# A change to a kernel

A Trainium2 kernel in raw Bass. Each change is traced through the code before it is run; then its result is given, and at the end why.

## The inputs

From the reference program:

~~~python
kernel_name = 'mk_recurrent_d1_jaxref_r8_f6d5a3'
~~~

The reference program's inputs, by name, type and shape:

~~~text
L0_attn_x: float32 [4, 256, 512]
L0_attn_codes_attn: int32 [4, 512, 512]
L0_attn_scales_attn: float32 [4, 512, 8]
L0_attn_codes_gu: int32 [2, 1792, 512]
L0_attn_scales_gu: float32 [2, 1792, 8]
L0_attn_codes_down: int32 [512, 1792]
L0_attn_scales_down: float32 [512, 28]
L0_attn_lora_A_h: float32 [6, 16, 512]
L0_attn_lora_A_down: float32 [16, 1792]
L0_attn_lora_B_attn: float32 [4, 512, 16]
L0_attn_lora_B_gu: float32 [2, 1792, 16]
L0_attn_lora_B_down: float32 [512, 16]
L0_ffn_w1: float32 [1792, 512]
L0_ffn_mean_w1: float32 [1792, 512]
L0_ffn_w2: float32 [512, 1792]
L0_ffn_mean_w2: float32 [512, 1792]
L0_ffn_w3: float32 [1792, 512]
L0_ffn_mean_w3: float32 [1792, 512]
~~~

## The kernel

This version passes the check below. Parts that the changes do not touch are left out, as marked.

~~~python
import concourse.bass as bass
from concourse import mybir
from contextlib import ExitStack
P = 128
TOKENS, HID, INTER, RANK = 1024, 512, 1792, 16
BLOCK = 64
EPS = 1e-5
CHUNKS = INTER // P
HC = HID // P
TT = TOKENS // P
HALF = TOKENS // 2
TRIO = 3 * HID
GATE, UP, DOWN = 0, 1, 2
HI, LO = 0, 1
PASSES = [(HI, HI), (HI, LO), (LO, HI)]
FIRST = 4
UNITS = 3 * FIRST
SCAN_TILES = 5
SCAN_W, SCAN_MEAN = 5, 3
SIGN_SLOTS = 2
POOL_SCAN = [7, 8, 9, 10, 11, 12, 13, 14]
DVE_SUMS = [3, 4, 5, 6, 7, 8, 9, 10, 11, 12, 13, 14]
SUMS = SCAN_TILES + FIRST
GROUPS = [(0, 1, 2), (3, 4, 5), (6, 7, 8), (9, 10, 11), (12, 13),
          (14, 15), (16, 17, 18), (19, 20, 21), (22, 23, 24), (25, 26, 27)]
LAST = len(GROUPS) - 1
FFN_GROUPS = 5
H_SLOTS = 4
DN_SLOTS = 6
Y_SLOTS = 4
ROWS3 = 96
B0 = CHUNKS
NF4_STEP = 0.30380725860595703
NF4_START = -3.5571088790893555
NF4_RAMPS = [
    (-0.14346742630004883, 2.0353081226348877, 1.8810608386993408),
    (-0.04986381530761719, 0.6367983818054199, 0.5173912048339844),
    (-0.01675271987915039, 0.19196128845214844, 0.11900568008422852),
    (-0.008541107177734375, 0.08733153343200684, 0.03021693229675293),
    (-0.0056018829345703125, 0.048647403717041016, 0.009434223175048828),
]
UNIT_STEP = 0.3038071095943451
UNIT_START = -11.7084379196167
UNIT_RAMPS = [
    (-0.4722309112548828, 6.699328422546387, 6.191615104675293),
    (-0.16413021087646484, 2.096066474914551, 1.7030296325683594),
    (-0.05514240264892578, 0.6318511962890625, 0.39171504974365234),
    (-0.02811431884765625, 0.2874641418457031, 0.09946346282958984),
    (-0.018438339233398438, 0.16012096405029297, 0.031052589416503906),
]
RAMPS = len(NF4_RAMPS)
STAGES = ["D0", 4, 5, 6, "D1", 7, 8, 9, "D2", 10, 11, 12, "D3", 13, "X", "D4", "T", 14, 15, 16, "D5", 17, 18, 19, "D6",
          20, 21, 22, "D7", 23, 24, 25, "D8", 26, 27, "D9"]
BEFORE = dict(zip(STAGES[1:], STAGES))
SPLIT_IN = {"D0": 4, 4: 5, 5: 6, "D1": 7, 7: 8, 8: 9, "D2": 10, 10: 11, 11: 12, "D3": 13, "D4": 14, 14: 15, 15: 16,
            "D5": 17, 17: 18, 18: 19, "D6": 20, 20: 21, 21: 22, "D7": 23, 23: 24, 24: 25, "D8": 26, 26: 27}
ATTN_COUNT = {"D0": (0, 3), 4: (0, 3), 5: (0, 2), 6: (0, 4), "D1": (0, 4), 7: (0, 3), 8: (0, 2), 9: (0, 4),
              "D2": (0, 4), 10: (0, 3), 11: (0, 2), 12: (0, 4), "D3": (0, 8), 13: (0, 5)}
NF4_COUNT = {"X": (5, 0), "D4": (0, 4), "T": (0, 1), 14: (0, 3), 15: (2, 2), 16: (0, 4), "D5": (0, 3), 17: (1, 3),
             18: (2, 2), 19: (0, 4), "D6": (0, 5), 20: (0, 3), 21: (1, 3), 22: (0, 4), "D7": (0, 5), 23: (0, 3),
             24: (0, 4), 25: (0, 4), "D8": (0, 2)}
def ranges(counts):
    found, at = {}, 0
    for stage in STAGES:
        first, after = counts.get(stage, (0, 0))
        found[stage] = (range(at, at + first), range(at + first, at + first + after))
        at += first + after
    return found
ATTN_STEPS, NF4_STEPS = ranges(ATTN_COUNT), ranges(NF4_COUNT)
ATTN_SIDE = [(4, 3), ("D1", 0), (7, 0), (7, 2), (8, 0), (8, 2),
             (8, 3), (9, 2), ("D2", 2), ("D2", 5), ("D2", 7), (10, 1),
             (10, 2), (11, 0), (12, 2), ("D3", 0), ("D3", 1), ("D3", 3),
             ("D3", 4), ("D3", 5), (13, 0), (13, 1), (13, 2), (13, 3)]
SIDES = len(ATTN_SIDE)
LORA_SIDE = {}
for stage in STAGES:
    if SPLIT_IN.get(stage, 0) >= B0:
        ahead = BEFORE[stage]
        if ahead == "T":
            LORA_SIDE["D4", 6] = SPLIT_IN[stage]
        else:
            LORA_SIDE[ahead, 7 if ahead == "X" else 3 if type(ahead) is int else 6] = SPLIT_IN[stage]
def scan_on_pool(k):
    return k in POOL_SCAN
def pool_tiles(k):
    return sum(t <= k for t in POOL_SCAN)
def dve_tiles(k):
    return k + 1 - pool_tiles(k)
def dve_sums(k):
    return sum(t <= k for t in DVE_SUMS)
def act_sums(k):
    return k + 1 - dve_sums(k)
def gu_count(k, kind=UP):
    if k < FIRST:
        return FIRST * kind + k + 1
    return 2 * FIRST + k - FIRST + 1
def half_count(k, th):
    return 2 * k + th + 1
def block_kernel(nc, x, xT_in, w_in, mean_in, codes_in, scales_in, codes_attn, scale_qkv_in, scale_o_in,
                 A_qkv_in, B_qkv_in, A_o_in, B_o_in, A_gu_in, B_gu_in, A_down_in, B_down_in, out, sign_kept):
    f32, f32r = mybir.dt.float32, mybir.dt.float32r
    i8, u8 = mybir.dt.int8, mybir.dt.uint8
    ALU, ACT, AX = mybir.AluOpType, mybir.ActivationFunctionType, mybir.AxisListType
    x_v = x.rearrange("b s h -> (b s) h").rearrange("(t p) h -> p t h", p=P)
    xT_v = xT_in.rearrange("(q p) t -> p q t", p=P)
    out_v = out.rearrange("(q p) t -> p q t", p=P)
    ctx = ExitStack()
    with ctx:
        def sb(name, shape, dt=f32):
            return ctx.enter_context(nc.sbuf_tensor(name, shape, dt))
        def sem(name):
            return ctx.enter_context(nc.semaphore(name))
        ramp_bias = sb("ramp_bias", [P, 2, RAMPS])
        abs_sums = sb("abs_sums", [P, 3 * SUMS])
        abs_part = sb("abs_part", [P, 3])
        coeff = sb("coeff", [P, 3])
        scale_qkv = sb("scale_qkv", [P, 4, 3, 8])
        xT = sb("xT", [P, 2, HC, TOKENS], f32r)
        with nc.sbuf_tensor("xn", [P, TT, HID], f32) as xn:
            pass
        y = sb("y", [P, HC, TOKENS])
        with nc.sbuf_tensor("silu_gate", [P, H_SLOTS, 2, TOKENS], f32) as silu_gate:
            pass
        with nc.sbuf_tensor("A_down_raw", [P, 2 * TOKENS], f32) as A_down_raw:
            pass
        with nc.sbuf_tensor("h_slots01", [P, 2, 2, TOKENS], f32), \
                nc.sbuf_tensor("B_gu_raw", [P, 2 * TOKENS], f32) as B_gu_raw, \
                nc.sbuf_tensor("A_gu", [P, 2, HC, ROWS3], f32r) as A_gu, \
                nc.sbuf_tensor("A_gu_raw", [P, HC, ROWS3], f32) as A_gu_raw, \
                nc.sbuf_tensor("B_down_raw", [P, HID], f32) as B_down_raw:
            pass
        h = sb("h", [P, H_SLOTS, 2, TOKENS], f32r)
        gu = sb("gu", [P, 2, 2, 2, HID], f32r)
        with nc.sbuf_tensor("dn_units", [P, FIRST, 2, HID], f32), \
                nc.sbuf_tensor("junk", [P, HID], f32) as junk, \
                nc.sbuf_tensor("ident", [P, P], f32) as ident, \
                nc.sbuf_tensor("ones", [P, P], f32) as ones, \
                nc.sbuf_tensor("stats", [P, TT, 6], f32) as stats, \
                nc.sbuf_tensor("moments", [P, TT, 2], f32) as moments, \
                nc.sbuf_tensor("ln", [P, 5, TT], f32) as ln, \
                nc.sbuf_tensor("inv_std", [P, TT], f32) as inv_std, \
                nc.sbuf_tensor("scale_qkv_raw", [P, 4, 3, 8], f32) as scale_qkv_raw:
            pass
        dn = sb("dn", [P, DN_SLOTS, 2, HID], f32r)
        with nc.sbuf_tensor("base", [P, 2, TRIO], f32) as base, \
                nc.sbuf_tensor("sign", [P, 2, TRIO], i8) as sign, \
                nc.sbuf_tensor("attn_codes", [P, 2, 2, HID], u8) as attn_codes, \
                nc.sbuf_tensor("attn_acc", [P, 2, 2, HID], f32) as attn_acc, \
                nc.sbuf_tensor("attn_ramp", [P, 2, 2, HID], f32) as attn_ramp, \
                nc.sbuf_tensor("scale_o", [P, HID], f32) as scale_o:
            pass
        with nc.sbuf_tensor("acc1", [P, TRIO], f32) as acc1, \
                nc.sbuf_tensor("scale", [P, TRIO], f32) as scale, \
                nc.sbuf_tensor("codes", [P, 2, TRIO], u8) as codes, \
                nc.sbuf_tensor("acc0", [P, TRIO], f32) as acc0, \
                nc.sbuf_tensor("ramp", [P, 2, TRIO], f32) as ramp:
            pass
        with nc.sbuf_tensor("acc1_scale_codes", [P, 2 * TRIO + 2 * TRIO // 4], f32), \
                nc.sbuf_tensor("x_again", [P, HC, TOKENS], f32) as x_again:
            pass
        unit_st = sb("unit_st", [P, 9, 2, HID])
        acc = [acc0, acc1]
        with nc.sbuf_tensor("scan_w", [P, SCAN_W, 2 * HID], f32) as scan_w, \
                nc.sbuf_tensor("scan_mean", [P, SCAN_MEAN, 2 * HID], f32) as scan_mean, \
                nc.sbuf_tensor("sign_st", [P, SIGN_SLOTS, 2 * HID], i8) as sign_st:
            pass
        with nc.sbuf_tensor("attn_raw", [P, 4, HID], f32) as attn_raw, \
                nc.sbuf_tensor("MT_acc", [P, HC, HID], f32) as MT_acc:
            pass
        with nc.sbuf_tensor("y2", [P, HC, TOKENS], f32) as y2:
            pass
        MT = sb("MT", [P, 2, HC, HID], f32r)
        qk_sum = attn_raw[:, 0, :]
        with nc.sbuf_tensor("w_qkv32", [P, 2, HID], f32) as w_qkv32, \
                nc.sbuf_tensor("w_o32", [P, 2, HID], f32) as w_o32:
            pass
        with nc.sbuf_tensor("w_qkv", [P, 2, HID], f32r) as w_qkv, \
                nc.sbuf_tensor("w_o", [P, 2, HID], f32r) as w_o, \
                nc.sbuf_tensor("A_qkv", [P, HID], f32r) as A_qkv, \
                nc.sbuf_tensor("B_qkv_hi", [P, HID], f32r) as B_qkv_hi, \
                nc.sbuf_tensor("B_qkv_lo", [P, HID], f32r) as B_qkv_lo, \
                nc.sbuf_tensor("A_o", [P, HID], f32r) as A_o, \
                nc.sbuf_tensor("B_o", [P, HID], f32r) as B_o:
            pass
        B_gu = sb("B_gu", [P, 2, INTER], f32r)
        T3 = sb("T3", [P, TOKENS], f32r)
        with nc.sbuf_tensor("unit_lr", [P, 2, 2, HID], f32) as unit_lr:
            pass
        A_down = sb("A_down", [P, INTER], f32r)
        B_down = sb("B_down", [P, HID], f32r)
        with nc.sbuf_tensor("unit_end", [P, 2, HID], f32) as unit_end:
            pass
        y_part = sb("y_part", [P, Y_SLOTS, HALF])
        def unit_pair(u):
            return unit_st[:, u] if u < 9 else unit_lr[:, u - 9] if u < 11 else unit_end
        def unit_raw(u):
            return unit_pair(u)[:, 0, :]
        def unit_base(u):
            return unit_pair(u)[:, 1, :]
        def unit_split(u):
            return gu[:, (u % FIRST) // 2, u % 2] if u < 2 * FIRST else dn[:, u - 2 * FIRST]
        def gu_weight(k, kind):
            return gu[:, k // 2, k % 2] if k < FIRST else gu[:, k % 2, kind]
        def weight32(k, first, end):
            return base[:, k % 2, first:end] if k < B0 else acc[k % 2][:, first:end]
        sign_T = dn[:, 0, HI, :]
        def silu_buf(k, th):
            return silu_gate[:, k % H_SLOTS, LO, th * HALF:(th + 1) * HALF]
        def h_part(k, part, th):
            return h[:, k % H_SLOTS, part, th * HALF:(th + 1) * HALF]
        def pb(name):
            return ctx.enter_context(nc.psum_tensor(name, [P, HALF], f32))
        gate_ps = [pb("gate_ps0"), pb("gate_ps1")]
        up_ps = [pb("up_ps0"), pb("up_ps1")]
        down_ps = [pb("down_ps0"), pb("down_ps1"), pb("down_ps2")]
        side_ps = pb("side_ps")
        x_ps = [down_ps[0], down_ps[1], up_ps[0], up_ps[1], gate_ps[0], gate_ps[1], down_ps[2], side_ps]
        early_ps = [down_ps[0], down_ps[1]]
        x1_ps = [down_ps[0], down_ps[1], down_ps[2], side_ps, gate_ps[0], gate_ps[1], up_ps[0], up_ps[1]]
        x_loaded = [sem(f"x_loaded{n}") for n in range(4)]
        const_ready = sem("const_ready")
        ln_step = sem("ln_step")
        root_done = sem("root_done")
        xn_ready = sem("xn_ready")
        xT_tr = sem("xT_tr")
        xT_hi = sem("xT_hi")
        xT_lo = sem("xT_lo")
        scan_w_loaded = [sem(f"scan_w_loaded{n}") for n in range(SCAN_W)]
        scan_mean_loaded = [sem(f"scan_mean_loaded{n}") for n in range(SCAN_MEAN)]
        scan_diff = sem("scan_diff")
        scan_diff_pool = sem("scan_diff_pool")
        scan_sign = sem("scan_sign")
        scan_abs = sem("scan_abs")
        scan_abs_dve = sem("scan_abs_dve")
        sign_stored = [sem(f"sign_stored{n}") for n in range(SIGN_SLOTS)]
        unit_loaded = [sem(f"unit_loaded{u}") for u in range(UNITS)]
        unit_diff_dve = sem("unit_diff_dve")
        unit_diff_pool = sem("unit_diff_pool")
        unit_abs = sem("unit_abs")
        unit_sign = sem("unit_sign")
        unit_made = sem("unit_made")
        early_part = sem("early_part")
        early_gate = sem("early_gate")
        part_ready = sem("part_ready")
        total_ready = sem("total_ready")
        coeff_ready = sem("coeff_ready")
        base_loaded = [sem("base_loaded0"), sem("base_loaded1")]
        sign_loaded = [sem("sign_loaded0"), sem("sign_loaded1")]
        ffn_made = sem("ffn_made")
        gu_hi = sem("gu_hi")
        gu_lo = sem("gu_lo")
        dn_hi = sem("dn_hi")
        dn_lo = sem("dn_lo")
        gate_done = sem("gate_done")
        up_done = sem("up_done")
        silu_done = sem("silu_done")
        h_made = sem("h_made")
        h_hi = sem("h_hi")
        h_lo = sem("h_lo")
        down_done = sem("down_done")
        y_out = sem("y_out")
        y_added = [sem(f"y_added{n}") for n in range(Y_SLOTS)]
        y_silu = sem("y_silu")
        scales_loaded = sem("scales_loaded")
        scales_ready = sem("scales_ready")
        attn_loaded = [sem("attn_loaded0"), sem("attn_loaded1")]
        scale_o_loaded = sem("scale_o_loaded")
        attn_start = sem("attn_start")
        attn_ramped = sem("attn_ramped")
        attn_added = sem("attn_added")
        attn_scaled = sem("attn_scaled")
        attn_sum = sem("attn_sum")
        attn_hi = sem("attn_hi")
        attn_lo = sem("attn_lo")
        attn_raw_loaded = sem("attn_raw_loaded")
        attn_third = sem("attn_third")
# ... lines 277 to 313 left out
        def diff_wait(engine, k):
            if scan_on_pool(k):
                engine.wait_ge(scan_diff_pool, pool_tiles(k))
            else:
                engine.wait_ge(scan_diff, dve_tiles(k))
        def sum_wait(engine, k):
            if act_sums(k):
                engine.wait_ge(scan_abs, act_sums(k))
            if dve_sums(k):
                engine.wait_ge(scan_abs_dve, dve_sums(k))
        def scan_loaded(engine, k):
            engine.wait_ge(scan_w_loaded[k % SCAN_W], 16 * (k // SCAN_W) + 16)
            engine.wait_ge(scan_mean_loaded[k % SCAN_MEAN], 16 * (k // SCAN_MEAN) + 16)
        def tile_slice(t):
            return t % HC, slice(t // HC * HALF, (t // HC + 1) * HALF)
        @block.sync
        def _(sp):
            for n in range(4):
                sp.dma_start(xn[:, 2 * n:2 * n + 2, :], x_v[:, 2 * n:2 * n + 2, :]).then_inc(x_loaded[n], 16)
            def load_scan(k):
                kind, c = k // SCAN_TILES, FIRST + 2 * (k % SCAN_TILES)
                if k >= SCAN_MEAN:
                    diff_wait(sp, k - SCAN_MEAN)
                sp.dma_start(scan_mean[:, k % SCAN_MEAN, :].rearrange("p (c n) -> p c n", c=2),
                             mean_in[c:c + 2, :, kind, :].rearrange("c p n -> p c n")
                             ).then_inc(scan_mean_loaded[k % SCAN_MEAN], 16)
                if k >= SCAN_W:
                    sp.wait_ge(scan_sign, k - SCAN_W + 1)
# ... lines 342 to 345 left out
            def load_unit(u):
                kind, c = u // FIRST, u % FIRST
                sp.dma_start(unit_raw(u), w_in[c, :, kind, :]).then_inc(unit_loaded[u], 16)
                sp.dma_start(unit_base(u), mean_in[c, :, kind, :]).then_inc(unit_loaded[u], 16)
            def load_ffn(k):
# ... lines 351 to 356 left out
                for kind in range(3):
                    tile = SCAN_TILES * kind + (k - FIRST) // 2
                    sp.wait_ge(sign_stored[tile % SIGN_SLOTS], 16 * (tile // SIGN_SLOTS + 1))
                sp.dma_start(sign[:, k % 2, :], sign_kept[k - FIRST]).then_inc(sign_loaded[k % 2], 16)
            def load_attn(a):
# ... lines 362 to 377 left out
            def load_codes(k):
                if k < B0 + 2:
                    sp.wait_ge(ffn_made, 3 * (B0 - FIRST))
                else:
                    sp.wait_ge(nf4_ramped, RAMPS * (k - 1 - B0))
                sp.dma_start(codes[:, k % 2, :], codes_in[k - B0].rearrange("p m n -> p (m n)")
                             ).then_inc(codes_loaded[k % 2], 16)
            def load_scale(k):
                if k == B0:
                    sp.wait_ge(dn_lo, B0)
                    sp.wait_ge(gu_lo, gu_count(B0 - 1))
                else:
                    sp.wait_ge(nf4_scaled, k - B0)
                for part in range(2):
                    sp.dma_start(scale[64 * part:64 * part + 64, :],
                                 scales_in[k - B0, part:part + 1, :].to_broadcast([64, TRIO])).then_inc(scale_loaded, 16)
# ... lines 394 to 460 left out
        def _(pool):
# ... lines 462 to 495 left out
            def unit_subtract(u):
                pool.wait_ge(unit_loaded[u], 32)
                nc.gpsimd.tensor_tensor(unit_raw(u), unit_raw(u), unit_base(u), ALU.subtract
                                        ).then_inc(unit_diff_pool, 1)
            def scan_subtract(k):
                scan_loaded(pool, k)
                nc.gpsimd.tensor_tensor(scan_w[:, k % SCAN_W, :], scan_w[:, k % SCAN_W, :], scan_mean[:, k % SCAN_MEAN, :],
                                        ALU.subtract).then_inc(scan_diff_pool, 1)
            def y_add(g):
                for t in range(TT):
                    q = TT * (g - 1) + t
                    hq, sl = tile_slice(t)
                    pool.wait_ge(y_out, TT * g + t + 1)
                    pool.dma_start((y if g < FFN_GROUPS else y2)[:, hq, sl], y_part[:, q % Y_SLOTS, :], accum_op=ALU.add
                                   ).then_inc(y_added[q % Y_SLOTS], 16)
            for kind in (UP, DOWN):
                for n in range(SCAN_TILES):
                    if scan_on_pool(SCAN_TILES * kind + n):
                        scan_subtract(SCAN_TILES * kind + n)
                    if n > 0:
                        unit_subtract(FIRST * kind + n - 1)
# ... lines 517 to 535 left out
        def _(act):
# ... lines 537 to 539 left out
            def x_high(t):
                act.wait_ge(xT_tr, t + 1)
                nc.scalar.activation(xT[:, HI, :, t * P:(t + 1) * P],
                                     x_ps[t].rearrange("p (c t) -> p c t", c=HC), ACT.Copy).then_inc(xT_hi, 1)
            def scan_signs(k):
                kind, n = k // SCAN_TILES, k % SCAN_TILES
                diff_wait(act, k)
                if k >= SIGN_SLOTS:
                    act.wait_ge(sign_stored[k % SIGN_SLOTS], 16 * (k // SIGN_SLOTS))
                nc.scalar.activation(sign_st[:, k % SIGN_SLOTS, :], scan_w[:, k % SCAN_W, :], ACT.Sign
                                     ).then_inc(scan_sign, 1)
                if k not in DVE_SUMS:
                    nc.scalar.activation(scan_w[:, k % SCAN_W, :], scan_w[:, k % SCAN_W, :], ACT.Abs,
                                         accum_out=abs_sums[:, SUMS * kind + n:SUMS * kind + n + 1]).then_inc(scan_abs, 1)
                act.wait_ge(scan_sign, k + 1)
                act.dma_start(sign_kept[2 * n:2 * n + 2, :, kind * HID:(kind + 1) * HID].rearrange("c p n -> p c n"),
                              sign_st[:, k % SIGN_SLOTS, :].rearrange("p (c n) -> p c n", c=2)
                              ).then_inc(sign_stored[k % SIGN_SLOTS], 16)
            def unit_sum(u):
                kind, c = u // FIRST, u % FIRST
                column = SUMS * kind + SCAN_TILES + c
                if u < FIRST:
                    act.wait_ge(unit_diff_dve, u + 1)
                else:
                    act.wait_ge(unit_diff_pool, u - FIRST + 1)
                if u > 0:
                    act.wait_ge(unit_abs, u)
                nc.scalar.activation(junk[:, :], unit_raw(u), ACT.Abs, accum_out=abs_sums[:, column:column + 1]
                                     ).then_inc(unit_abs, 1)
            def early_high():
                act.wait_ge(unit_loaded[0], 32)
                nc.scalar.activation(gu_weight(0, GATE)[:, HI, :], unit_base(0), ACT.Copy).then_inc(gu_hi, 1)
            def early_sign():
                act.wait_ge(unit_diff_dve, 1)
                nc.scalar.activation(sign_T, unit_raw(0), ACT.Sign).then_inc(unit_sign, 1)
            def unit_signs(u):
                nc.scalar.activation(unit_raw(u), unit_raw(u), ACT.Sign).then_inc(unit_sign, 1)
            def unit_high(u):
                act.wait_ge(unit_made, u)
                if FIRST <= u < 2 * FIRST:
                    act.wait_ge(gate_done, half_count(u - FIRST, 1))
                nc.scalar.activation(unit_split(u)[:, HI, :], unit_base(u), ACT.Copy
                                     ).then_inc(gu_hi if u < 2 * FIRST else dn_hi, 1)
# ... lines 583 to 608 left out
            def silu(k, th):
                if k == 0:
                    act.wait_ge(early_gate, th + 1)
                else:
                    act.wait_ge(gate_done, half_count(k, th))
                ps = early_ps[th] if k == 0 else gate_ps[th]
                nc.scalar.activation(silu_buf(k, th), ps[:, :], ACT.Silu, scale=1.0 if k < B0 else UNIT_STEP
                                     ).then_inc(silu_done, 1)
            def h_high(k, th):
                act.wait_ge(h_made, half_count(k, th))
                nc.scalar.activation(h_part(k, HI, th), up_ps[th][:, :], ACT.Copy).then_inc(h_hi, 1)
# ... lines 620 to 632 left out
            def attn_table_high():
# ... lines 634 to 639 left out
                nc.scalar.activation(A_o[:, :], attn_raw[:, 2, :], ACT.Copy).then_inc(attn_table_hi, 1)
                for slot in range(SIGN_SLOTS):
                    act.wait_ge(sign_stored[slot], 16 * len(range(slot, 3 * SCAN_TILES, SIGN_SLOTS)))
                nc.scalar.activation(B_o[:, :], attn_raw[:, 3, :], ACT.Copy).then_inc(attn_table_hi, 1)
            def attn_step(s):
# ... lines 645 to 663 left out
                mi, at = (s - 14) // 10, (s - 14) % 10
                if at == 0 and 0 <= mi < 4:
                    act.wait_ge(side_used, 6 * mi + 1)
                    nc.scalar.activation(w_qkv[:, HI, :], w_qkv32[:, LO, :], ACT.Copy).then_inc(attn_hi, 1)
                    act.wait_ge(side_used, 6 * mi + 2)
                    nc.scalar.activation(w_o[:, HI, :], w_o32[:, LO, :], ACT.Copy).then_inc(attn_hi, 1)
            def nf4_step(s):
                n, j = s // RAMPS, s % RAMPS
                k = B0 + n
                slope, _, _ = UNIT_RAMPS[j]
                if j == 0:
                    act.wait_ge(codes_loaded[k % 2], 16 * (n // 2) + 16)
                if s < 2:
                    act.wait_ge(attn_added, 8 * RAMPS)
                    act.wait_ge(side_used, 6 * 3 + 2)
                else:
                    act.wait_ge(nf4_added, s - 1)
                nc.scalar.activation(ramp[:, s % 2, :], codes[:, k % 2, :], ACT.Relu,
                                     bias=ramp_bias[:, 1, j:j + 1], scale=slope).then_inc(nf4_ramped, 1)
            def steps(stage, part, first=0, end=None):
                for s in ATTN_STEPS[stage][part][first:end]:
                    attn_step(s)
                for s in NF4_STEPS[stage][part][first:end]:
                    nf4_step(s)
            def split(stage):
                if stage in SPLIT_IN:
                    gu_high(SPLIT_IN[stage])
                    dn_high(SPLIT_IN[stage])
            def phase(k):
                if BEFORE[k] == k - 1:
                    h_high(k - 1, 1)
                steps(k, 0)
                steps(k, 1, 0, 1)
                silu(k, 0)
                split(k)
                steps(k, 1, 1, 2)
                silu(k, 1)
                steps(k, 1, 2, 3)
                h_high(k, 0)
                steps(k, 1, 3)
            def down_stage(g):
                stage = f"D{g}"
                if type(BEFORE.get(stage, 3)) is int:
                    h_high(BEFORE.get(stage, 3), 1)
                steps(stage, 0)
                for t in range(TT):
                    y_evict(g, t)
                    if t == 1:
                        split(stage)
                    else:
                        steps(stage, 1, max(t - 1, 0), max(t, 1) if t < TT - 1 else None)
            def A_down_high():
                act.wait_ge(A_down_loaded, 16)
                act.wait_ge(dn_lo, FIRST)
                nc.scalar.activation(A_down[0:ROWS3, :], A_down_raw[0:ROWS3, 0:INTER], ACT.Copy).then_inc(A_down_hi, 1)
            def small_high():
                act.wait_ge(small_loaded, 32)
                nc.scalar.activation(B_down_raw[0:ROWS3, :], B_down_raw[0:ROWS3, :], ACT.Copy, scale=1.0 / UNIT_STEP
                                     ).then_inc(small_scaled, 1)
                nc.scalar.activation(A_gu[:, HI, :, :], A_gu_raw[:, :, :], ACT.Copy).then_inc(small_hi, 1)
                act.wait_ge(small_scaled, 1)
                nc.scalar.activation(B_down[0:ROWS3, :], B_down_raw[0:ROWS3, :], ACT.Copy).then_inc(small_hi, 1)
            def B_gu_scale(kind):
                act.wait_ge(B_gu_loaded, 16 * kind + 16)
                nc.scalar.activation(B_gu_raw[0:ROWS3, 0:INTER], B_gu_raw[0:ROWS3, 0:INTER], ACT.Copy,
                                     scale=1.0 / UNIT_STEP).then_inc(B_gu_scaled, 1)
            def B_gu_high(kind):
                act.wait_ge(B_gu_scaled, kind + 1)
                if kind == 0:
                    act.wait_ge(side_done, SIDES)
                nc.scalar.activation(B_gu[0:ROWS3, kind, :], B_gu_raw[0:ROWS3, 0:INTER], ACT.Copy).then_inc(B_gu_hi, 1)
            scan_signs(0)
            for t in range(4):
                x_high(t)
            early_high()
            scan_signs(1)
            for t in range(4, TT):
                x_high(t)
            unit_sum(0)
            early_sign()
            scan_signs(2)
            unit_sum(1)
            scan_signs(3)
            unit_sum(2)
            unit_signs(1)
            scan_signs(4)
            unit_sum(3)
            unit_signs(2)
            unit_high(1)
            unit_signs(3)
            silu(0, 0)
            scan_signs(5)
            unit_high(2)
            silu(0, 1)
            scan_signs(6)
            unit_high(3)
            silu(1, 0)
            unit_sum(4)
            scan_signs(7)
            silu(1, 1)
            unit_sum(5)
            silu(2, 0)
            scan_signs(8)
            unit_sum(6)
            unit_signs(4)
            silu(2, 1)
            scan_signs(9)
            unit_sum(7)
            unit_signs(5)
            silu(3, 0)
            unit_signs(6)
            unit_signs(7)
            scan_signs(10)
            unit_high(4)
            silu(3, 1)
            unit_high(5)
            unit_high(6)
            scan_signs(11)
            unit_high(7)
            unit_sum(8)
            h_high(0, 0)
            scan_signs(12)
            h_high(0, 1)
            unit_sum(9)
            scan_signs(13)
            h_high(1, 0)
            unit_sum(10)
            h_high(1, 1)
            scan_signs(14)
            unit_sum(11)
            for u in range(8, 12):
                unit_signs(u)
            h_high(2, 0)
            unit_high(8)
            unit_high(9)
            h_high(2, 1)
            unit_high(10)
            unit_high(11)
            h_high(3, 0)
            attn_table_high()
            for stage in STAGES[:-1]:
                if stage == "X":
                    h_high(13, 1)
                    steps("X", 0, 0, 2)
                    for t in range(TT):
                        hq, sl = tile_slice(t)
                        act.wait_ge(x1_done, HC if t < HC else TT)
                        nc.scalar.activation(xT[:, HI, hq, sl], x1_ps[t][:, :], ACT.Copy).then_inc(x1_hi, 1)
                        if t == 1:
                            small_high()
                        if t < RAMPS - 2:
                            steps("X", 0, t + 2, t + 3)
                elif stage == "T":
                    steps("T", 1)
                    for th in range(2):
                        act.wait_ge(T_done, th + 1)
                        nc.scalar.activation(T3[0:ROWS3, th * HALF:(th + 1) * HALF], up_ps[th][0:ROWS3, :], ACT.Copy
                                             ).then_inc(T_hi, 1)
                elif type(stage) is int:
                    phase(stage)
                    if stage == 11:
                        A_down_high()
                    if stage == 13:
                        for c in range(HC):
                            act.wait_ge(side_used, SIDES)
                            nc.scalar.activation(MT[:, HI, c, :], MT_acc[:, c, :], ACT.Copy).then_inc(MT_hi, 1)
                        B_gu_scale(GATE)
                        B_gu_high(GATE)
                    if stage == 16:
                        for slot in range(Y_SLOTS):
                            act.wait_ge(y_added[slot], 16 * TT * (FFN_GROUPS - 1) // Y_SLOTS)
                        for hq in range(HC):
                            nc.scalar.activation(y[:, hq, :], y[:, hq, :], ACT.Silu).then_inc(y_silu, 1)
                else:
                    down_stage(int(stage[1]))
                    if stage == "D4":
                        B_gu_scale(UP)
                        B_gu_high(UP)
            h_high(27, 1)
        @block.vector
        def _(dve):
            for which, ramps in enumerate((NF4_RAMPS, UNIT_RAMPS)):
                for j, (_, start, _) in enumerate(ramps):
                    nc.vector.memset(ramp_bias[:, which, j:j + 1], start)
            def scan_subtract(k):
                scan_loaded(dve, k)
                nc.vector.tensor_tensor(scan_w[:, k % SCAN_W, :], scan_w[:, k % SCAN_W, :], scan_mean[:, k % SCAN_MEAN, :],
                                        ALU.subtract).then_inc(scan_diff, 1)
            def scan_sum(k):
                kind, n = k // SCAN_TILES, k % SCAN_TILES
                diff_wait(dve, k)
                nc.vector.tensor_reduce(abs_sums[:, SUMS * kind + n:SUMS * kind + n + 1], scan_w[:, k % SCAN_W, :],
                                        axis=AX.X, op=ALU.add, apply_absolute_value=True).then_inc(scan_abs_dve, 1)
            def unit_subtract(u):
                dve.wait_ge(unit_loaded[u], 32)
                nc.vector.tensor_tensor(unit_raw(u), unit_raw(u), unit_base(u), ALU.subtract
                                        ).then_inc(unit_diff_dve, 1)
            for t in range(TT):
                dve.wait_ge(x_loaded[t // 2], 16)
                nc.vector.bn_stats(stats[:, t, :], xn[:, t, :]).then_inc(ln_step, 1)
            dve.wait_ge(ln_step, TT)
            for t in range(TT):
                last = nc.vector.bn_aggr(moments[:, t, :], stats[:, t, :])
            last.then_inc(xn_ready, 1)
            dve.wait_ge(xn_ready, 1)
            nc.vector.tensor_scalar(ln[:, 0, :], moments[:, :, 1], EPS, None, ALU.add).then_inc(ln_step, 1)
            scan_subtract(0)
            dve.wait_ge(root_done, 1)
            nc.vector.reciprocal(ln[:, 2, :], ln[:, 1, :]).then_inc(xn_ready, 1)
# ... lines 873 to 881 left out
            def normalise(t):
                nc.vector.tensor_scalar(xn[:, t, :], xn[:, t, :], moments[:, t, 0:1], inv_std[:, t:t + 1],
                                        ALU.subtract, ALU.mult).then_inc(xn_ready, 1)
            def x_low(t):
                dve.wait_ge(xT_hi, t + 1)
                nc.vector.tensor_tensor(xT[:, LO, :, t * P:(t + 1) * P],
                                        x_ps[t].rearrange("p (c t) -> p c t", c=HC),
                                        xT[:, HI, :, t * P:(t + 1) * P].bitcast(f32), ALU.subtract).then_inc(xT_lo, 1)
            def take_coeff(m):
                sum_wait(dve, SCAN_TILES * (m + 1) - 1)
                dve.wait_ge(unit_abs, FIRST * (m + 1))
                nc.vector.tensor_reduce(abs_part[:, m:m + 1], abs_sums[:, SUMS * m:SUMS * (m + 1)],
                                        axis=AX.X, op=ALU.add).then_inc(part_ready, 1)
                dve.wait_ge(total_ready, m + 1)
                nc.vector.tensor_scalar(coeff[:, m:m + 1], side_ps[:, m:m + 1], 1.0 / (INTER * HID), None, ALU.mult
                                        ).then_inc(coeff_ready, 1)
                dve.wait_ge(coeff_ready, m + 1)
            def unit_make(u):
                kind = u // FIRST
                dve.wait_ge(unit_sign, u + 1)
                nc.vector.scalar_tensor_tensor(unit_base(u), unit_raw(u), coeff[:, kind:kind + 1], unit_base(u),
                                               ALU.mult, ALU.add).then_inc(unit_made, 1)
            def unit_low(u):
                if u < 2 * FIRST:
                    dve.wait_ge(gu_hi, u + 1)
                else:
                    dve.wait_ge(dn_hi, u - 2 * FIRST + 1)
                nc.vector.tensor_tensor(unit_split(u)[:, LO, :], unit_base(u), unit_split(u)[:, HI, :].bitcast(f32),
                                        ALU.subtract).then_inc(gu_lo if u < 2 * FIRST else dn_lo, 1)
            def ffn_make(k):
                dve.wait_ge(base_loaded[k % 2], 16 * ((k - FIRST) // 2) + 16)
                dve.wait_ge(sign_loaded[k % 2], 16 * ((k - FIRST) // 2) + 16)
                for kind in (GATE, UP, DOWN):
                    sl = slice(kind * HID, (kind + 1) * HID)
                    nc.vector.scalar_tensor_tensor(base[:, k % 2, sl], sign[:, k % 2, sl], coeff[:, kind:kind + 1],
                                                   base[:, k % 2, sl], ALU.mult, ALU.add).then_inc(ffn_made, 1)
            def gu_low(k):
                dve.wait_ge(gu_hi, gu_count(k))
                nc.vector.tensor_tensor(gu[:, k % 2, :, LO, :], weight32(k, 0, 2 * HID).rearrange("p (m n) -> p m n", m=2),
                                        gu[:, k % 2, :, HI, :].bitcast(f32), ALU.subtract).then_inc(gu_lo, 1)
            def dn_low(k):
                dve.wait_ge(dn_hi, k + 1)
                nc.vector.tensor_tensor(dn[:, k % DN_SLOTS, LO, :], weight32(k, 2 * HID, TRIO),
                                        dn[:, k % DN_SLOTS, HI, :].bitcast(f32), ALU.subtract).then_inc(dn_lo, 1)
            def lora_add(k):
                dve.wait_ge(nf4_scaled, k - B0 + 1)
                dve.wait_ge(side_done, SIDES + k - B0 + 1)
                nc.vector.tensor_tensor(weight32(k, 2 * HID, TRIO), weight32(k, 2 * HID, TRIO), side_ps[:, :], ALU.add
                                        ).then_inc(side_used, 1)
            def h_make(k, th):
                dve.wait_ge(silu_done, half_count(k, th))
                dve.wait_ge(up_done, half_count(k, th))
                if k < B0:
                    nc.vector.tensor_tensor(up_ps[th][:, :], silu_buf(k, th), up_ps[th][:, :], ALU.mult
                                            ).then_inc(h_made, 1)
                else:
                    nc.vector.scalar_tensor_tensor(up_ps[th][:, :], up_ps[th][:, :], UNIT_STEP, silu_buf(k, th),
                                                   ALU.mult, ALU.mult).then_inc(h_made, 1)
            def h_low(k, th):
                dve.wait_ge(h_hi, half_count(k, th))
                nc.vector.tensor_tensor(h_part(k, LO, th), up_ps[th][:, :], h_part(k, HI, th).bitcast(f32),
                                        ALU.subtract).then_inc(h_lo, 1)
            def attn_blocks(t):
                return t.rearrange("p w (b n) -> p (w b) n", n=BLOCK)
# ... lines 946 to 1022 left out
            def steps(stage, part, first=0, end=None):
                for s in ATTN_STEPS[stage][part][first:end]:
                    attn_step(s)
                for s in NF4_STEPS[stage][part][first:end]:
                    nf4_step(s)
            def split(stage):
                if stage in SPLIT_IN:
                    if SPLIT_IN[stage] >= B0:
                        lora_add(SPLIT_IN[stage])
                    gu_low(SPLIT_IN[stage])
                    dn_low(SPLIT_IN[stage])
            def make(stage):
                if SPLIT_IN.get(stage, B0) < B0:
                    ffn_make(SPLIT_IN[stage])
            def phase(k):
                if BEFORE[k] == k - 1:
                    h_make(k - 1, 1)
                make(k)
                steps(k, 0)
                if BEFORE[k] == k - 1:
                    h_low(k - 1, 1)
                steps(k, 1, 0, 1)
                split(k)
                steps(k, 1, 1, 2)
                h_make(k, 0)
                steps(k, 1, 2, 3)
                h_low(k, 0)
                steps(k, 1, 3)
            def down_stage(g):
                stage = f"D{g}"
                if type(BEFORE.get(stage, 3)) is int:
                    h_make(BEFORE.get(stage, 3), 1)
                make(stage)
                steps(stage, 0)
                if type(BEFORE.get(stage, 3)) is int:
                    h_low(BEFORE.get(stage, 3), 1)
                steps(stage, 1, 0, 1)
                split(stage)
                steps(stage, 1, 1)
            def A_down_low():
                dve.wait_ge(A_down_hi, 1)
                nc.vector.tensor_tensor(A_down[32:64, :], A_down_raw[32:64, 0:INTER], A_down[32:64, :].bitcast(f32),
                                        ALU.subtract).then_inc(A_down_lo, 1)
            def small_low():
                dve.wait_ge(small_hi, 2)
                nc.vector.tensor_tensor(A_gu[:, LO, :, :], A_gu_raw[:, :, :], A_gu[:, HI, :, :].bitcast(f32), ALU.subtract
                                        ).then_inc(small_lo, 1)
                nc.vector.tensor_tensor(B_down[64:96, :], B_down_raw[64:96, :], B_down[64:96, :].bitcast(f32),
                                        ALU.subtract).then_inc(small_lo, 1)
            def B_gu_low_rows(kind):
                dve.wait_ge(B_gu_hi, kind + 1)
                nc.vector.tensor_tensor(B_gu[64:96, kind, :], B_gu_raw[64:96, 0:INTER],
                                        B_gu[64:96, kind, :].bitcast(f32), ALU.subtract).then_inc(B_gu_lo, 1)
            def early_low():
                dve.wait_ge(gu_hi, 1)
                nc.vector.tensor_tensor(gu_weight(0, GATE)[:, LO, :], unit_base(0),
                                        gu_weight(0, GATE)[:, HI, :].bitcast(f32), ALU.subtract).then_inc(gu_lo, 1)
            def early_sum(th):
                dve.wait_ge(gate_done, th + 1)
                nc.vector.tensor_scalar(silu_buf(0, th), up_ps[th][:, :], coeff[:, GATE:GATE + 1], None, ALU.mult
                                        ).then_inc(early_part, 1)
                dve.wait_ge(early_part, th + 1)
                nc.vector.tensor_tensor(early_ps[th][:, :], early_ps[th][:, :], silu_buf(0, th), ALU.add
                                        ).then_inc(early_gate, 1)
            for t in range(4):
                normalise(t)
            scan_subtract(1)
            for t in range(4, TT):
                normalise(t)
            for t in range(4):
                x_low(t)
            early_low()
            unit_subtract(0)
            for t in range(4, TT):
                x_low(t)
            scan_subtract(2)
            unit_subtract(1)
            scan_subtract(3)
            unit_subtract(2)
            scan_sum(3)
            scan_subtract(4)
            unit_subtract(3)
            scan_sum(4)
            take_coeff(GATE)
            unit_make(1)
            early_sum(0)
            unit_low(1)
            scan_subtract(5)
            unit_make(2)
            early_sum(1)
            unit_low(2)
            scan_subtract(6)
            unit_make(3)
            scan_sum(5)
            unit_low(3)
            for k in range(6, 10):
                scan_sum(k)
            take_coeff(UP)
            for u in range(4, 8):
                unit_make(u)
                if u > 4:
                    unit_low(u - 1)
            unit_low(7)
            scan_sum(10)
            h_make(0, 0)
            h_low(0, 0)
            scan_sum(11)
            h_make(0, 1)
            h_low(0, 1)
            scan_sum(12)
            h_make(1, 0)
            h_low(1, 0)
            scan_sum(13)
            h_make(1, 1)
            h_low(1, 1)
            scan_sum(14)
            take_coeff(DOWN)
            unit_make(8)
            unit_make(9)
            h_make(2, 0)
            unit_make(10)
            h_low(2, 0)
            unit_make(11)
            h_make(2, 1)
            unit_low(8)
            h_low(2, 1)
            unit_low(9)
            unit_low(10)
            h_make(3, 0)
            unit_low(11)
            h_low(3, 0)
            for stage in STAGES[:-1]:
                if stage == "X":
                    h_make(13, 1)
                    steps("X", 0, 0, 1)
                    h_low(13, 1)
                    steps("X", 0, 1, 2)
                    for t in range(TT):
                        hq, sl = tile_slice(t)
                        dve.wait_ge(x1_hi, t + 1)
                        nc.vector.tensor_tensor(xT[:, LO, hq, sl], x1_ps[t][:, :], xT[:, HI, hq, sl].bitcast(f32),
                                                ALU.subtract).then_inc(x1_lo, 1)
                        if t == 2:
                            small_low()
                        if t == 6:
                            B_gu_low_rows(GATE)
                        if t < RAMPS - 2:
                            steps("X", 0, t + 2, t + 3)
                elif stage == "T":
                    steps("T", 1)
                    for th in range(2):
                        dve.wait_ge(T_hi, th + 1)
                        sl = slice(th * HALF, (th + 1) * HALF)
                        nc.vector.tensor_tensor(T3[32:64, sl], up_ps[th][32:64, :], T3[32:64, sl].bitcast(f32),
                                                ALU.subtract).then_inc(T_lo, 1)
                elif type(stage) is int:
                    phase(stage)
                    if stage == 11:
                        A_down_low()
                    if stage == 13:
                        for c in range(HC):
                            dve.wait_ge(MT_hi, c + 1)
                            nc.vector.tensor_tensor(MT[:, LO, c, :], MT_acc[:, c, :], MT[:, HI, c, :].bitcast(f32),
                                                    ALU.subtract).then_inc(MT_lo, 1)
                else:
                    down_stage(int(stage[1]))
                    if stage == "D4":
                        B_gu_low_rows(UP)
            h_make(27, 1)
            h_low(27, 1)
            for t in range(TT):
                hq, sl = tile_slice(t)
                n = TT * LAST + t
                dve.wait_ge(down_done, n + 1)
                dve.wait_ge(z_ready, 2 * t + 2)
                nc.vector.scalar_tensor_tensor(y[:, hq, sl], down_ps[n % 3][:, :], UNIT_STEP, y[:, hq, sl],
                                               ALU.mult, ALU.mult).then_inc(gated, 1)
                dve.wait_ge(gated, t + 1)
                nc.vector.tensor_tensor(y[:, hq, sl], y[:, hq, sl], y2[:, hq, sl], ALU.add).then_inc(out_ready, 1)
        @block.tensor
        def _(pe):
            pe.wait_ge(const_ready, 3)
            for t in range(TT):
                pe.wait_ge(xn_ready, 6 + t + 1)
                for c in range(HC):
                    last = nc.tensor.matmul(x_ps[t][:, c * P:(c + 1) * P], xn[:, t, c * P:(c + 1) * P], ident[:],
                                            is_transpose=True, start=(c == 0), stop=(c == HC - 1))
                last.then_inc(xT_tr, 1)
            def early_mean(th):
                pe.wait_ge(gu_lo, 1)
                pe.wait_ge(xT_lo, TT // 2 * (th + 1))
                for hc in range(HC):
                    for w_part, x_part in PASSES:
                        nc.tensor.matmul(early_ps[th][:, :], gu_weight(0, GATE)[:, w_part, hc * P:(hc + 1) * P],
                                         xT[:, x_part, hc, th * HALF:(th + 1) * HALF],
                                         start=(hc == 0 and w_part == x_part == HI),
                                         stop=(hc == HC - 1 and w_part == LO))
            def early_signs(th):
                pe.wait_ge(unit_sign, 1)
                for hc in range(HC):
                    for x_part in (HI, LO):
                        last = nc.tensor.matmul(up_ps[th][:, :], sign_T[:, hc * P:(hc + 1) * P],
                                                xT[:, x_part, hc, th * HALF:(th + 1) * HALF],
                                                start=(hc == 0 and x_part == HI), stop=(hc == HC - 1 and x_part == LO))
                last.then_inc(gate_done, 1)
            def total(m):
                pe.wait_ge(part_ready, m + 1)
                nc.tensor.matmul(side_ps[:, m:m + 1], ones[:], abs_part[:, m:m + 1], start=True, stop=True
                                 ).then_inc(total_ready, 1)
# ... lines 1232 to 1277 left out
            def lora_qkv(mi):
                if mi == 0:
                    pe.wait_ge(coeff_ready, 3)
                    pe.wait_ge(attn_table_lo, 5)
                    pe.wait_ge(attn_table_hi, 4)
                else:
                    pe.wait_ge(side_used, 6 * mi)
                nc.tensor.matmul(side_ps[:, :], B_qkv_hi[:, mi * P:(mi + 1) * P], A_qkv[:, :], start=True, stop=False)
                nc.tensor.matmul(side_ps[:, :], B_qkv_lo[:, mi * P:(mi + 1) * P], A_qkv[:, :], start=False, stop=True
                                 ).then_inc(side_done, 1)
            def lora_o(mi):
                pe.wait_ge(side_used, 6 * mi + 1)
                nc.tensor.matmul(side_ps[:, :], A_o[:, mi * P:(mi + 1) * P], B_o[:, :], start=True, stop=True
                                 ).then_inc(side_done, 1)
            def fold(mi, hc):
                pe.wait_ge(attn_lo, 2 * mi + 2)
                pe.wait_ge(side_used, 6 * mi + 2 + hc)
                for a_part, b_part in PASSES:
                    last = nc.tensor.matmul(side_ps[:, :], w_qkv[:, a_part, hc * P:(hc + 1) * P], w_o[:, b_part, :],
                                            start=(a_part == b_part == HI), stop=(a_part == LO))
                last.then_inc(side_done, 1)
            def lora_down(k):
                pe.wait_ge(side_used, SIDES + k - B0)
                if k == B0:
                    pe.wait_ge(x1_lo, 4)
                    pe.wait_ge(A_down_lo, 1)
                    pe.wait_ge(small_lo, 2)
                c = k - B0
                nc.tensor.matmul(side_ps[:, :], A_down[0:ROWS3, c * P:(c + 1) * P], B_down[0:ROWS3, :],
                                 start=True, stop=True).then_inc(side_done, 1)
# ... lines 1308 to 1318 left out
            def phase(k):
                project(k, GATE, 0)
                aside(k, 0)
                project(k, GATE, 1)
                aside(k, 1)
                project(k, UP, 0)
                aside(k, 2)
                project(k, UP, 1)
                aside(k, 3)
            def down_stage(g):
                for t in range(TT):
                    down(g, t)
                    aside(f"D{g}", t)
# ... lines 1332 to 1384 left out
def kernel(**inputs):
# ... lines 1386 to 1388 left out
    def get(name):
        return np.asarray(inputs["L0_" + name])
    def project_tiles(w):
        return w.reshape(CHUNKS, P, HC, P).transpose(0, 3, 2, 1).reshape(CHUNKS, P, HID)
    def down_tiles(w):
        return w.T.reshape(CHUNKS, P, HID)
    def trio(gate, up, down):
        return np.ascontiguousarray(np.stack([project_tiles(gate), project_tiles(up), down_tiles(down)], 2))
    def project_scales(s):
        return s.reshape(CHUNKS, P, HC, 2).transpose(0, 3, 2, 1).reshape(CHUNKS, 2, HID)
    def rows_at(places, width):
        t = np.zeros((P, width), np.float32)
        for at, rows in places:
            t[at:at + rows.shape[0]] = rows
        return t
# ... lines 1404 to 1435 left out
    args = [nc.dram_tensor(name, a.shape, mybir.dt.from_np(a.dtype), kind="ExternalInput").ap()
            for name, a in arrays.items()]
    args.append(nc.dram_tensor("out", (HID, TOKENS), mybir.dt.float32, kind="ExternalOutput").ap())
    args.append(nc.dram_tensor("sign_kept", (CHUNKS - FIRST, P, TRIO), mybir.dt.int8, kind="Internal").ap())
# ... lines 1440 to 1443 left out
~~~

## The check

Each version is built for the chip and then run in the instruction-level simulator with its race detector on. The run must end, and the outputs must be finite and agree with the reference within bounds. A version can fail by a data race, a semaphore race, a deadlock, NaN or inf, wrong values, a read of memory that it has not written, or a refusal by the build. The simulator fills memory that was never written with NaN and refuses most reads of bytes that still belong to an earlier tile.

## Change 1, to the kernel above

~~~diff
--- before.py
+++ after.py
@@ -17,9 +17,9 @@
 UNITS = 3 * FIRST
 SCAN_TILES = 5
 SCAN_W, SCAN_MEAN = 5, 3
-SIGN_SLOTS = 2
-POOL_SCAN = [7, 8, 9, 10, 11, 12, 13, 14]
-DVE_SUMS = [3, 4, 5, 6, 7, 8, 9, 10, 11, 12, 13, 14]
+SIGN_SLOTS = 4
+POOL_SCAN = []
+DVE_SUMS = [3, 4, 6, 8, 9, 11, 13, 14]
 SUMS = SCAN_TILES + FIRST
 GROUPS = [(0, 1, 2), (3, 4, 5), (6, 7, 8), (9, 10, 11), (12, 13),
           (14, 15), (16, 17, 18), (19, 20, 21), (22, 23, 24), (25, 26, 27)]
@@ -161,8 +161,7 @@
         unit_st = sb("unit_st", [P, 9, 2, HID])
         acc = [acc0, acc1]
         with nc.sbuf_tensor("scan_w", [P, SCAN_W, 2 * HID], f32) as scan_w, \
-                nc.sbuf_tensor("scan_mean", [P, SCAN_MEAN, 2 * HID], f32) as scan_mean, \
-                nc.sbuf_tensor("sign_st", [P, SIGN_SLOTS, 2 * HID], i8) as sign_st:
+                nc.sbuf_tensor("scan_mean", [P, SCAN_MEAN, 2 * HID], f32) as scan_mean:
             pass
         with nc.sbuf_tensor("attn_raw", [P, 4, HID], f32) as attn_raw, \
                 nc.sbuf_tensor("MT_acc", [P, HC, HID], f32) as MT_acc:
@@ -188,7 +187,8 @@
             pass
         A_down = sb("A_down", [P, INTER], f32r)
         B_down = sb("B_down", [P, HID], f32r)
-        with nc.sbuf_tensor("unit_end", [P, 2, HID], f32) as unit_end:
+        with nc.sbuf_tensor("unit_end", [P, 2, HID], f32) as unit_end, \
+                nc.sbuf_tensor("sign_st", [P, SIGN_SLOTS, 2 * HID], i8) as sign_st:
             pass
         y_part = sb("y_part", [P, Y_SLOTS, HALF])
         def unit_pair(u):
@@ -746,8 +746,8 @@
             scan_signs(3)
             unit_sum(2)
             unit_signs(1)
+            unit_sum(3)
             scan_signs(4)
-            unit_sum(3)
             unit_signs(2)
             unit_high(1)
             unit_signs(3)
@@ -773,14 +773,14 @@
             silu(3, 0)
             unit_signs(6)
             unit_signs(7)
-            scan_signs(10)
             unit_high(4)
             silu(3, 1)
             unit_high(5)
             unit_high(6)
+            unit_high(7)
+            scan_signs(10)
+            unit_sum(8)
             scan_signs(11)
-            unit_high(7)
-            unit_sum(8)
             h_high(0, 0)
             scan_signs(12)
             h_high(0, 1)
@@ -1113,29 +1113,35 @@
             unit_low(2)
             scan_subtract(6)
             unit_make(3)
-            scan_sum(5)
+            scan_sum(6)
             unit_low(3)
-            for k in range(6, 10):
-                scan_sum(k)
+            scan_subtract(7)
+            scan_subtract(8)
+            scan_sum(8)
+            scan_subtract(9)
+            scan_sum(9)
             take_coeff(UP)
             for u in range(4, 8):
                 unit_make(u)
                 if u > 4:
                     unit_low(u - 1)
+            scan_subtract(10)
             unit_low(7)
-            scan_sum(10)
+            scan_subtract(11)
+            scan_sum(11)
             h_make(0, 0)
+            scan_subtract(12)
             h_low(0, 0)
-            scan_sum(11)
             h_make(0, 1)
+            scan_subtract(13)
             h_low(0, 1)
-            scan_sum(12)
+            scan_sum(13)
             h_make(1, 0)
+            scan_subtract(14)
             h_low(1, 0)
-            scan_sum(13)
+            scan_sum(14)
             h_make(1, 1)
             h_low(1, 1)
-            scan_sum(14)
             take_coeff(DOWN)
             unit_make(8)
             unit_make(9)
~~~

### Trace

1. The diff in order.
   - Constants: `SIGN_SLOTS` 2→4, `POOL_SCAN` emptied, `DVE_SUMS` becomes `[3, 4, 6, 8, 9, 11, 13, 14]`. They touch `sign_stored`, `scan_diff`, `scan_diff_pool`, `scan_abs`, `scan_abs_dve`.
   - `sign_st` leaves the `scan_w`/`scan_mean` overlay.
   - `sign_st` joins `unit_end`, doubled to 4096 bytes.
   - ACT: `unit_sum(3)` precedes `scan_signs(4)`.
   - ACT: `unit_high(7)`, `scan_signs(10)`, `unit_sum(8)`, `scan_signs(11)` are reordered.
   - DVE: `scan_subtract(7)` to `(14)` are added; sums of 5, 7, 10, 12 go.

2. Sum counters. ACT runs Abs for tiles not in `DVE_SUMS`: 0, 1, 2, 5, 7, 10, 12. DVE calls `scan_sum` for 3, 4, 6, 8, 9, 11, 13, 14, in rising order. `take_coeff(GATE)` needs `scan_abs` 3 and `scan_abs_dve` 2. UP needs 5 and 5, and DVE's five are 3, 4, 6, 8, 9, all ahead of it. DOWN needs 7 and 8. All 15 scan columns of `abs_sums` are written exactly once.

3. Subtract counters. `diff_wait` now always takes `scan_diff >= k + 1`. The DVE calls are 0, 1, 2, …, 14 in rising order with none missing. Does Pool still try some? `if scan_on_pool(...)` is false for all, so Pool runs only `unit_subtract(4..11)`. Those wait for `unit_loaded` alone, so Pool is freer than before.

4. Where is `sign_st` now? Offsets are taken after `unit_st`, with the scopes releasing their space. `scan_w` is 20480 bytes and `scan_mean` 12288, ending at 32768. The old `sign_st` was 32768–34816, the same bytes as `B_o`. `MT` ends at 16384, `B_gu` at 30720, `T3` at 34816, `A_down` at 41984 and `B_down` at 44032. `unit_end` is 44032–48128; the new `sign_st` is 48128–52224. `y_part` is 44032 + 8192 = 52224. The top does not move, so space is no issue. The new `sign_st` shares bytes with `y_part` slots 2 and 3.

5. Can `y_part` be written while a sign store still reads `sign_st`? The body of `y_evict` is left out. It is called on ACT in `down_stage`, after `attn_table_high()`. There ACT waits `16 * len(range(slot, 15, 4))`: 64, 64, 64, 48 for slots 0–3. The stores per slot are tiles 0,4,8,12; 1,5,9,13; 2,6,10,14; and 3,7,11. The waits therefore cover every store. The Trainium skill's DMA page says that the full increment means the data has landed, so reads are over too. Pool's `y_add` touches `y_part` only after `y_out`, which follows the eviction. This alias is ordered.

6. Slot reuse in `scan_signs`. For k=4 the wait is `sign_stored[0] >= 16`, tile 0. For k=9, slot 1 needs 32: tiles 1 and 5. For k=14, slot 2 needs 48: tiles 2, 6, 10. Each semaphore has one store in flight. `load_ffn` waits `16 * (tile // SIGN_SLOTS + 1)`; tile 14 gives 64 on slot 2, which is the total of tiles 2, 6, 10, 14. Tile 11 gives 48 on slot 3. These are reachable.

7. `unit_sum(3)` before `scan_signs(4)`. It needs `unit_diff_dve >= 4`. DVE reaches `unit_subtract(3)` after `scan_subtract(4)`, whose load has no `scan_sign` wait (k < `SCAN_W`). Could SP hold unit 3's load behind a later scan load? In the passing order `load_scan(8)` needs tile 5's difference, which follows `take_coeff(GATE)` and `unit_abs >= 4`. So unit 3 is issued before that load, and loads up to 7 need only signs of tiles 0–2. No cycle.

8. Middle of the scan, DVE against ACT. After `unit_low(3)` (gu_hi 4, ACT's `unit_high(3)` following `scan_signs(6)`), DVE does tiles 7, 8, 9. `load_scan(7)` needs diff of 4 and 3 signs; 8 needs diff of 5 and 4 signs; 9 needs diff of 6 and 5 signs. ACT has passed `scan_signs(4)` by then. `take_coeff(UP)` waits `unit_abs >= 8` and the Abs of tile 7. ACT reaches these through silu for gates 1 and 2, which need the already finished `unit_low(1)` and `unit_low(2)`. ACT's `scan_signs(7)`, `(8)`, `(9)` find their differences issued before `take_coeff(UP)`.

9. Then `unit_make(4..7)` interleaves with `unit_low`. `unit_low(6)` needs gu_hi 7, from `unit_high(6)`. ACT runs `unit_high(4)`, `silu(3, 1)`, and 5, 6, 7, all ahead of `scan_signs(10)`, which needs `scan_subtract(10)` after `unit_low(6)`. Under the old ACT order `scan_signs(10)` stood ahead of `unit_high(4)` and would have blocked; the move removes that. `unit_high(7)` needs 7 makes, and `unit_make(7)` precedes `unit_low(6)`.

10. Last stretch. `scan_subtract(10)` needs load 10: diff 7, 6 signs. Tile 11 needs diff 8, 7 signs. Tile 12 needs diff 9, 8 signs. `h_low(0, 0)` waits for `h_high(0, 0)`, which follows `scan_signs(11)`, whose difference DVE issued earlier. `h_low(0, 1)` waits behind `scan_signs(12)`, subtracted before `h_low(0, 0)`. `h_low(1, 0)` waits behind `scan_signs(13)`, subtracted before `h_low(0, 1)`. `scan_signs(14)` follows `h_high(1, 1)`, which needs `h_make(1, 1)`, after `scan_subtract(14)` on DVE. No loop.

11. SP order for the later units is left out. `load_scan(13)` waits for tile 10's difference, now behind `take_coeff(UP)` and hence units 4–7. In the old code Pool subtracted tile 10 after `unit_subtract(7)`, so those unit loads were already ahead. `load_scan(14)` needs diff 11 and 10 signs; neither requires unit 8, since `unit_sum(8)` comes after `scan_signs(10)`. This closes too.

12. Slot safety of `scan_w`: DVE does not read tiles 5, 7, 10, 12, whose in-place Abs runs on ACT, after subtracting. DVE's sums wait `scan_diff` first, so the Vector same-engine read-after-write rule is met. Lines 342–345, which guard the reload, and the later overlay loads are left out; no printed line ties them to the old lists. The printed helpers `sum_wait` and `diff_wait` recompute from the lists.

13. Forecast. Counters, buffer reuse and queue order all close. The riskiest new access is the sign store's reading of the bytes of `y_part` slots 2 and 3. It is closed by the `sign_stored` loop in `attn_table_high`, which scales with `SIGN_SLOTS`. The remaining doubt lies in the unprinted overlay waits. A pass is expected.

Verdict before the run: it passes the check (chance of passing: 85 in 100).

### Result

The version passed the check.

## Why change 1 passed

A near version failed with a data race:

~~~text
RaceCondition: Single-core race (core 0)
WRITE(unit_lr) without proper synchronization with prior op READ(sign_st) that updates sign_stored2 to 32, but this WRITE only waited on sign_stored2 >= 16. Both are SDMA packets (numbered per (queue, engine) ring, over the whole run, in the order their producers registered them): prior is packets on HWDGE queue of Activation (qActDynamicHW) engines 0,1,2,3,4,5,6,7,8,9,10,11,12,13,14,15 (#6 on engine 0); current is packets on HWDGE queue of SP (qSPDynamicHW) engines 0,1,2,3,4,5,6,7,8,9,10,11,12,13,14,15 (#48 on engine 0): different DMA queues, and nothing but a waited semaphore orders packets  [cut]
[cut]
~~~

From that version to this one:

~~~diff
--- before.py
+++ after.py
@@ -162,6 +162,5 @@
         acc = [acc0, acc1]
         with nc.sbuf_tensor("scan_w", [P, SCAN_W, 2 * HID], f32) as scan_w, \
-                nc.sbuf_tensor("scan_mean", [P, SCAN_MEAN, 2 * HID], f32) as scan_mean, \
-                nc.sbuf_tensor("sign_st", [P, SIGN_SLOTS, 2 * HID], i8) as sign_st:
+                nc.sbuf_tensor("scan_mean", [P, SCAN_MEAN, 2 * HID], f32) as scan_mean:
             pass
         with nc.sbuf_tensor("attn_raw", [P, 4, HID], f32) as attn_raw, \
@@ -189,5 +188,6 @@
         A_down = sb("A_down", [P, INTER], f32r)
         B_down = sb("B_down", [P, HID], f32r)
-        with nc.sbuf_tensor("unit_end", [P, 2, HID], f32) as unit_end:
+        with nc.sbuf_tensor("unit_end", [P, 2, HID], f32) as unit_end, \
+                nc.sbuf_tensor("sign_st", [P, SIGN_SLOTS, 2 * HID], i8) as sign_st:
             pass
         y_part = sb("y_part", [P, Y_SLOTS, HALF])
@@ -774,12 +774,12 @@
             unit_signs(6)
             unit_signs(7)
-            scan_signs(10)
             unit_high(4)
             silu(3, 1)
             unit_high(5)
             unit_high(6)
+            unit_high(7)
+            scan_signs(10)
+            unit_sum(8)
             scan_signs(11)
-            unit_high(7)
-            unit_sum(8)
             h_high(0, 0)
             scan_signs(12)
~~~

The riskiest place is the new home of `sign_st`. `SIGN_SLOTS = 4` makes it 4 × 1024 = 4096 bytes. Counted from the end of `unit_st`, the old home starts at 32768 (`scan_w` 20480 + `scan_mean` 12288). With two slots it ended at 34816, where `T3` ends and `unit_lr` begins. With four it would end at 36864, so slots 2 and 3 cover exactly `unit_raw(9)`.

That is the near version's message: `WRITE(unit_lr)` against `READ(sign_st)` of the store that takes `sign_stored2` to 32. That store is tile 6, the second on slot 2. By the message, only a waited semaphore orders packets on different DMA queues.

Placed after `unit_end`, `sign_st` fills 48128–52224, the bytes of `y_part` slots 2 and 3. The loop in `attn_table_high`, `act.wait_ge(sign_stored[slot], 16 * len(range(slot, 3 * SCAN_TILES, SIGN_SLOTS)))`, waits for 64, 64, 64 and 48, which is every store, before the `down_stage` calls. The full increment as proof is the Trainium skill's DMA page.

The ACT reorder matters too. In the near order `scan_signs(10)` precedes `unit_high(4)`, while DVE's `scan_subtract(10)` follows `unit_low(4)`, which waits `gu_hi` 5: a cycle by the code, not run past the reported race.

On a chip. No chip run of this version is shown, and a pass in the simulator leaves that open.

The trace in hindsight. The forecast was right. Steps 4 and 5 decided it: the new offsets, the alias with `y_part`, and the waits of 64, 64, 64 and 48. Step 9 rightly found the block that the ACT reorder removes; it would already bite at `unit_low(4)`. Step 4 gave the old two-slot range but did not extend it to four slots, so it missed the overlap with `unit_lr` that makes the move necessary. Steps 5, 7, 11 and 12 rested partly on left-out lines: `y_evict`, the issue order on SP and the reload guards. The pass settles those doubts for this run in the simulator.

To carry over. When a staging buffer inside an overlay gains slots, add up its new end in bytes against every name laid over it, and check that each new neighbour's first write waits for the last store out of each slot. When subtracts move to another engine's queue, retrace that queue against the consumers for cycles.
